# A change to a kernel

A Trainium2 kernel in raw Bass. Each change is traced through the code before it is run; then its result is given, and at the end why.

## The inputs

From the reference program:

~~~python
kernel_name = 'mk_xattn_ffn_d1_seqx_r8_f3c8b1'
~~~

The reference program's inputs, by name, type and shape:

~~~text
x: float32 [64, 64, 256]
ctx_2048: float32 [64, 64, 256]
L0_xattn_Wq: float32 [64, 64]
L0_xattn_bq: float32 [64]
L0_xattn_Wk: float32 [64, 64]
L0_xattn_bk: float32 [64]
L0_xattn_Wv: float32 [64, 64]
L0_xattn_bv: float32 [64]
L0_xattn_Wo: float32 [64, 64]
L0_xattn_bo: float32 [64]
L0_ffn_Wr: float32 [16, 256]
L0_ffn_bias: float32 [16]
L0_ffn_Wg: float32 [16, 256, 128]
L0_ffn_Wu: float32 [16, 256, 128]
L0_ffn_Wd: float32 [16, 128, 256]
L0_ffn_sWg: float32 [256, 128]
L0_ffn_sWu: float32 [256, 128]
L0_ffn_sWd: float32 [128, 256]
~~~

## The kernel

This version passes the check below. Parts that the changes do not touch are left out, as marked.

~~~python
import itertools
from contextlib import ExitStack
import concourse.bass as bass
from concourse import mybir
ALU = mybir.AluOpType
ACT = mybir.ActivationFunctionType
AX = mybir.AxisListType
F32 = mybir.dt.float32
BF16 = mybir.dt.bfloat16
I32 = mybir.dt.int32
class Step:
    def __init__(self, r, i=None, turn=4):
        self.r, self.i, self.turn = r, i, turn
    def batch(self, off=0):
        return self.r + off if self.i is None else self.turn * self.i + (self.r + off)
    def pair(self, off=0):
        h = (self.r + off) // 2
        return h if self.i is None else self.turn // 2 * self.i + h
    def mod(self, n, off=0):
        return (self.r + off) % n
    def odd_pair(self, off=0):
        return (self.r + off) // 2 % 2
    def value(self, per_batch, add):
        v = per_batch * self.r + add
        return v if self.i is None else (self.turn * per_batch) * self.i + v
    def pairs(self, off, per=1, add=0):
        v = per * ((self.r + off) // 2) + add
        return v if self.i is None else (self.turn // 2 * per) * self.i + v
    def turns(self, off, n, per, add=0):
        v = per * ((self.r + off) // n) + add
        return v if self.i is None else (self.turn // n * per) * self.i + v
    def has(self, off, n=64):
        return self.i is not None or 0 <= self.r + off < n
def wait(eng, sem, value, most=None):
    if isinstance(value, int):
        if most is not None:
            value = min(value, most)
        if value <= 0:
            return
    eng.wait_ge(sem, value)
def xattn_moe(nc, x, ctx_in, w6, bias6, rope, ident_in, w_router, b_router, w_gu, w_down,
              shared_gu, shared_down, counts, below, out):
    NB, C, T = 64, 64, 256
    P = 128
    H, D = 8, 8
    ORDER = (0, 2, 4, 6, 1, 3, 5, 7)
    NP = NB // 2
    PARTS = 3
    KR = PARTS * PARTS * D
    MROW = 96
    SCALE = float(D) ** -0.5
    EPS = 1e-5
    E, I = 16, 128
    TT = NP
    NS = 79
    SLOT_NUMBERS = 80
    ROW = T + 4
    BIG = 1024.0
    REGION = 4224
    BLANK = E * REGION
    RING = 12
    GROUP = 4
    SIZES = (4,) * 7 + (2, 2)
    GROUPS = len(SIZES)
    W = GROUP * E
    NC = GROUPS * E
    def first_of(g):
        return sum(SIZES[:g])
    def ranked(g, ops):
        return 1 + sum(16 + n for n in SIZES[:g]) + ops
    def placed(g, k):
        return ranked(g, 12 + SIZES[g] + 2 * k + 2)
    EARLY = 28
    SPOTS = ((64, 3), (64, 5), (64, 7), (65, 3), (65, 6), (66, 3), (67, 4), (68, 1), (68, 4), (68, 6), (69, 1), (69, 4),
             (69, 6), (70, 0), (70, 2), (70, 4), (70, 6), *((71, k) for k in range(8)), *((72, k) for k in range(6)))
    def slots_for(g):
        return (2 * P * first_of(g + 1) + E * (P - 1)) // P
    LATE_COPY = 28
    PLACED = [(8 * g + 17, 6) for g in range(6)] + [(62, 6), (66, 1), (69, 2)]
    slots = nc.dram_tensor("slots", (BLANK + P, ROW), F32, kind="Internal").ap()
    results = nc.dram_tensor("results", (2 * TT * P, T), F32, kind="Internal").ap()
    SLOTS = PARTS + 2 * PARTS - 1
    scratch = nc.dram_tensor("parts", (NB, SLOTS, C, T), BF16, kind="Internal").ap()
    with ExitStack() as stack:
        def sb(name, shape, dt=F32):
            return stack.enter_context(nc.sbuf_tensor(name, shape, dt))
        def psum(name):
            return stack.enter_context(nc.psum_tensor(name, [P, 512], F32))
        def sem(name):
            return stack.enter_context(nc.semaphore(name))
        X = sb("X", [P, NP, T])
        ctx_kv = sb("ctx_kv", [P, 4, T])
        ctx_k, ctx_v = ctx_kv[:, 0:2], ctx_kv[:, 2:4]
# ... lines 94 to 110 left out
        QK = sb("QK", [P, 8, H, T], BF16)
        Q = [QK[:, i] for i in range(4)]
        K = [QK[:, 4 + i] for i in range(4)]
        M = sb("M", [P, 2, 2 * H])
        Mb = sb("Mb", [P, 2, 2, 2 * H], BF16)
        Mt = sb("Mt", [4 * H, 2, P], BF16)
        wide = sb("wide", [P, 8 * ROW])
        V = [wide[:, 1024 * i:1024 * i + 1024].rearrange("p (s b h e) -> p s b h e", s=2, b=2, h=H) for i in range(2)]
        Pr = [sb(f"Pr{i}", [P, 2 * T]) for i in range(H)]
        Vcols = [wide[:, 1024 * i:1024 * i + 1024] for i in range(2)]
        O = sb("O", [P, T])
        rden = sb("rden", [P, 16])
        On = [sb(f"On{i}", [P, 2, P]) for i in range(2)]
        OT = sb("OT", [P, T])
        st2 = sb("st2", [P, 6])
        mv2 = sb("mv2", [P, 2, 2])
        vv = sb("vv", [P, 2, 4])
        newton = sb("newton", [P, 3])
        ring = sb("ring", [P, RING, ROW])
        xT_all = sb("xT_all", [P, TT, 2, P])
        xTs = [xn[:, i].rearrange("p (c n) -> p c n", c=2) for i in range(2)]
        blank = sb("blank", [P, ROW])[:]
        wr = sb("wr", [P, 2, E])
        wgu = QK[:].bitcast(F32).rearrange("p a h t -> p (a h t)").rearrange("p (e c i) -> p e c i", e=E, c=2)
        wd = sb("wd", [P, E, T])
        late = parts_sb[:].bitcast(F32)
        sgu = late[:, 0:512].rearrange("p (c i) -> p c i", c=2)
        sd = late[:, 512:768]
        cnt = sb("cnt", [P, E + TT + SLOT_NUMBERS + E * E])
        low = sb("low", [P, 2, P])
        br = sb("br", [P, E])
        LG = sb("LG", [P, TT * E])
        route_sb = sb("route_sb", [P, 6, W])
        CU = sb("CU", [P, GROUPS + 1, W])
# ... lines 145 to 150 left out
        total, n_new, le, use = [sb(name, [P, NC]) for name in ("total", "n_new", "le", "use")]
# ... lines 152 to 159 left out
        prob = On[0][:, 0, :].rearrange("p (k n) -> p k n", n=TT)
        gate = On[1][:, 1, 0:2 * TT].rearrange("p (k n) -> p k n", n=TT)
        Lm, Le = Pr[4], Pr[5]
        ids_out = sb("ids_out", [P, 8], mybir.dt.int32)
        xg = wide[:].rearrange("p (a t) -> p a t", a=8)
        sg = work[:, 0:2].rearrange("p a b t -> p a (b t)")
        aT = [work[:, 2 + i].rearrange("p b t -> p (b t)") for i in range(2)]
        ar = [OT[:, P * i:P * i + P] for i in range(2)]
        ys = [Pr[n // 2][:, T * (n % 2):T * (n % 2) + T] for n in range(8)]
        pair_in = xT_all[:, 0:24].rearrange("p (m k n) c t -> p m k n (c t)", m=3, k=2, n=4)
        bank_s = [psum(f"bank_s{i}") for i in range(3)]
        bank_st = [psum(f"bank_st{i}") for i in range(2)]
        bank_o = psum("bank_o")
        bank_a = psum("bank_a")
        bank_b = psum("bank_b")
        tile_bank = (bank_a, bank_b)
        up_bank, mid_bank, down_bank = bank_st, (bank_o, bank_s[2]), bank_s[0:2]
        taken = [((n - 11) % 16 % 3, 1)[(n - 11) % 16 == 15] for n in range(2 * H)]
        S_BANK = (taken[:H], taken[H:])
        S_BACK = [[next(d for d in range(1, 9) if taken[H * m + k - d] == taken[H * m + k]) for k in range(H)]
                  for m in range(2)]
        s_x = [sem(f"s_xin{g}") for g in range(8)]
        s_w = sem("s_w")
        s_zero = sem("s_zero")
        s_pad = sem("s_pad")
        s_padc = sem("s_padc")
        s_wd = sem("s_wd")
        s_ck = [sem(f"s_ck{i}") for i in range(2)]
        s_cv = [sem(f"s_cv{i}") for i in range(2)]
        s_ptw = [sem(f"s_ptw{i}") for i in range(4)]
        s_stk = [sem(f"s_stk{i}") for i in range(4)]
        s_mr = [sem(f"s_mr{i}") for i in range(2)]
        s_st1 = sem("s_st1")
# ... lines 193 to 212 left out
        s_exp = sem("s_exp")
# ... lines 214 to 239 left out
        s_lge = sem("s_lge")
        s_pos = sem("s_pos")
        s_ex = sem("s_ex")
        s_rt = sem("s_rt")
        s_first = sem("s_first")
        s_fill_at = sem("s_fill_at")
        s_tab = sem("s_tab")
        s_tabt = sem("s_tabt")
        s_owner = sem("s_owner")
        s_carry = sem("s_carry")
        s_const = sem("s_const")
        s_late = sem("s_late")
        s_gu = sem("s_gu")
        s_sg = sem("s_sg")
        s_ssi = sem("s_ssi")
        s_sa = sem("s_sa")
        s_sd = sem("s_sd")
        s_sx = sem("s_sx")
        s_t = sem("s_t")
        s_te = sem("s_te")
        s_g = sem("s_g")
        s_si = sem("s_si")
        s_a = sem("s_a")
        s_h = sem("s_h")
        s_he = sem("s_he")
        s_d = sem("s_d")
        s_ye = sem("s_ye")
        s_comb = sem("s_comb")
        s_hs = sem("s_hs")
        s_second = sem("s_second")
        s_stored = sem("s_stored")
# ... lines 271 to 275 left out
        FIRST, LAST = -8, 73
        DRAIN = 64
        LOOP = None
        def steps(eng, step, first=FIRST, loop=LOOP, last=LAST, turn=4):
            for b in range(first, loop[0] if loop else last):
                step(Step(b, None, turn))
            if not loop:
                return
            with eng.Fori(loop[0] // turn, loop[1] // turn) as i:
                for r in range(turn):
                    step(Step(r, i, turn))
            for b in range(loop[1], last):
                step(Step(b, None, turn))
        def implied(eng, at, sem_, value):
            if at.r < 16 or at.r >= NS:
                wait(eng, sem_, value)
        PAD = 64
        MINUS = -1.0058441162109375
        Qf, Kf = [q.bitcast(F32) for q in Q], [k.bitcast(F32) for k in K]
        STORES = {}
# ... lines 296 to 307 left out
        def held_by_stores(r):
            return sum(any(what == "store" for what, *_ in STORES[q]) for q in STORES if q <= r)
        def shared_tile(at, k):
            return SPOTS.index((at.r, k)) if (at.r, k) in SPOTS else -1
        def fill_rows(half, engine):
            _, rows = nc.values_load_multi_w_load_instructions(
                fill_at[0:1, E // 2 * half:E // 2 * (half + 1)], engines=[engine], min_val=0, max_val=BLANK - P,
                skip_runtime_bounds_check_because="a region's first row and a count of at most 4096")
            return rows
        def apart(eng):
            eng.wait_ge(s_w, 48)
        block = stack.enter_context(nc.Block())
        @block.sync
        def _(sp):
            def load_x(g):
                sp.dma_start(X[:, 4 * g:4 * g + 4, :],
                             x.rearrange("(n p) t -> p n t", p=P)[:, 4 * g:4 * g + 4, :]).then_inc(s_x[g], 16)
# ... lines 325 to 331 left out
            def alone(sem_, value):
                wait(sp, sem_, known(value))
            def known(index):
                if not isinstance(index, int):
                    sp.compute_val(index)
                return index
            def load(dst, sems, at, off, pair):
                p = at.odd_pair(off)
                sp.dma_start(dst[:, p:p + 1, :].rearrange("p a t -> p (a t)"),
                             ctx_in.rearrange("(n p) t -> n p t", p=P)[bass.ds(pair, 1), :, :]
                             .rearrange("n p t -> (n p) t")).then_inc(sems[p], 16)
            def weights(n):
                e = 4 * n
                if n == 0:
                    sp.dma_start(wr[:], w_router.rearrange("(c p) i -> p c i", p=P)).then_inc(s_wr, 16)
                    sp.dma_start(br[:], b_router).then_inc(s_wr, 16)
                if n == 1:
                    sp.dma_start(cnt[:], counts).then_inc(s_wr, 16)
                    sp.dma_start(low[:], below).then_inc(s_wr, 16)
                if n == 2:
                    sp.wait_ge(s_blank, 2)
                    sp.dma_start(slots[BLANK:BLANK + P, :], blank).then_inc(s_fill, 16)
                sp.dma_start(wd[:, e:e + 4, :], w_down[e:e + 4].rearrange("e p t -> p e t")).then_inc(s_wx, 16)
            def late_weights():
                for n in range(4):
                    sp.wait_ge(s_ptw[n], (32, 64)[n % 2] * NP // 2)
                sp.dma_start(sgu, shared_gu.rearrange("(c p) i -> p c i", p=P)).then_inc(s_late, 16)
                sp.dma_start(sd, shared_down).then_inc(s_late, 16)
            def expert_weights():
                sp.wait_ge(s_ST, H * NB)
                for e in range(0, E, 4):
                    for c in range(2):
                        sp.dma_start(wgu[:, e:e + 4, c, :],
                                     w_gu.rearrange("e (c p) i -> p e c i", p=P)[:, e:e + 4, c, :]).then_inc(s_gu, 16)
            def step(at):
                if at.i is None and at.r == -7:
                    for g in range(1, 8):
                        load_x(g)
                if at.i is None and 0 <= at.r < 4:
                    weights(at.r)
                if at.i is None and at.r == 60:
                    late_weights()
                if at.i is None and at.r == DRAIN:
                    expert_weights()
                if at.r % 2 == 0 and at.has(8):
                    pair = known(at.pair(8))
                    alone(s_proj, at.value(1, 6))
                    load(ctx_k, s_ck, at, 8, pair)
                if at.r % 2 == 0 and at.has(4):
                    pair = known(at.pair(4))
                    alone(s_vp, at.pairs(4, add=-1))
                    load(ctx_v, s_cv, at, 4, pair)
                if at.i is None and at.r == -3:
                    sp.wait_ge(s_pad, 3)
                    sp.wait_ge(s_padc, 6)
                if at.has(3):
                    batch = known(at.batch(3))
                    c = at.mod(4, 3)
                    q_written, k_written = known(at.turns(3, 4, 32, 32)), known(at.turns(3, 4, 64, 64))
                    used = known(at.value(8, 0))
                    alone(s_ptw[2 * at.odd_pair(3)], q_written)
                    alone(s_ptw[2 * at.odd_pair(3) + 1], k_written)
                    alone(s_ST, used)
                    src = scratch[bass.ds(batch, 1)].rearrange("a s c t -> (a s) (c t)")
                    for dst, slot, turn in ((Q[c], 0, 0), (K[c], PARTS, C * T)):
                        g = src[slot:slot + 1]
                        rows = [[H * T, PARTS * D], [turn, PARTS], [1, H * T]]
                        sp.dma_start(dst[0:KR].rearrange("r h t -> r (h t)"),
                                     bass.AP(tensor=g.tensor, offset=g.offset, ap=rows)).then_inc(s_stk[c], 16)
                if at.has(1):
                    if at.r in STORES and at.r < DRAIN:
                        sp.wait_ge(s_stored, held_by_stores(at.r))
                    alone(s_tme, at.value(1, 2))
                    c = at.mod(4, 1)
                    m = at.mod(2, 1)
                    sp.dma_start(Q[c][MROW:MROW + 2].rearrange("r h t -> r (h t)"), Mt[:, m, :]).then_inc(s_mr[m], 16)
                if at.has(5):
                    pair = known(at.pair(5))
                    alone(s_pt, at.value(1, 6))
                    n, qk_ = at.mod(4, 5), at.mod(2, 5)
                    dst = scratch.rearrange("(n b) s c t -> n b c s t", b=2)
                    for half in range(2):
                        to = dst[bass.ds(pair, 1), half:half + 1].rearrange("n b c s t -> (n b c) s t")
                        own = parts[C * half:C * half + C, at.odd_pair(5), qk_]
                        sp.dma_start(to[:, PARTS * qk_:PARTS * qk_ + PARTS], own).then_inc(s_ptw[n], 16)
                        if qk_:
                            sp.dma_start(to[:, 2 * PARTS:SLOTS], own[:, 0:PARTS - 1, :]).then_inc(s_ptw[n], 16)
# ... lines 419 to 422 left out
            def feed(at):
                if at.has(0, NS):
                    read = known(at.value(1, -7))
                    row = early[at.r] if at.i is None and at.r < 8 else nc.values_load(first_row[0:1, bass.ds(at.batch(), 1)], engines=[mybir.EngineType.SP],
                                         min_val=0, max_val=BLANK,
                                         skip_runtime_bounds_check_because="at most the blank tile's row by its minimum")
                    alone(s_idc, read)
                    sp.dma_start(xg[:, at.mod(8), :], slots[bass.ds(row, P), :]).then_inc(s_xg[at.mod(8)], 16)
            sp.wait_ge(s_owner, 1)
            _, early = nc.values_load_multi_w_load_instructions(
                first_row[0:1, 0:8], engines=[mybir.EngineType.SP], min_val=0, max_val=BLANK,
                skip_runtime_bounds_check_because="at most the blank tile's row by its minimum")
            sp.wait_ge(s_first, 16 * TT)
            sp.wait_ge(s_second, 16 * TT)
            sp.wait_ge(s_fill, 16 * (E + 1))
            sp.wait_ge(s_PV, 2 * NB)
            res = results[0:2 * TT * P].rearrange("(k g p n) t -> p g k n t", k=2, n=4, p=P)
            put_rows = [0] * 8
            def gather(g):
# ... lines 442 to 446 left out
                if g == 0:
                    sp.wait_ge(s_sd, EARLY)
                if g >= 3:
                    sp.wait_ge(s_comb, first_of(g - 2))
# ... lines 451 to 454 left out
            def put_out(g):
                first, end = first_of(g), first_of(g + 1)
                sp.wait_ge(s_comb, end)
                sp.dma_start(out.rearrange("(n p) t -> p n t", p=P)[:, first:end], X[:, first:end, :]).then_inc(s_o[g % 2], 16)
# ... lines 459 to 474 left out
        def _(pool):
# ... lines 476 to 491 left out
            def number(g, k):
                first = GROUP * g % RING
                if GROUP * g < LATE_COPY:
                    wait(pool, (s_second, s_first)[k], 16 * GROUP * (g - 2 if k == 0 else g + 1))
                else:
                    first = (first + GROUP * k) % RING
                    wait(pool, s_second, 16 * GROUP * (g - 2 + k))
                nc.gpsimd.iota(ring[:, first:first + GROUP, T:T + 1].bitcast(I32), pattern=[[1, GROUP], [0, 1]],
                               base=TT * P * k + GROUP * P * g, channel_multiplier=GROUP).then_inc(s_id, 1)
                numbered[0] += 1
                pool.wait_ge(s_id, numbered[0])
            def scatter(g, k, first, end):
                pool.wait_ge(s_rt, placed(g, k))
                if k == 1 and first >= LATE_COPY:
                    pool.wait_ge(s_xc, (end - LATE_COPY) // 2)
                for n in range(first, end):
                    row = (n + GROUP * k if n >= LATE_COPY else n) % RING
                    pool.indirect_dma_start(
                        out=slots, out_offset=bass.IndirectOffsetOnAxis(ap=slot[:, k, n:n + 1], axis=0),
                        in_=ring[:, row, :], in_offset=None).then_inc((s_first, s_second)[k], 16)
            def step(at):
                if at.r % 2 == 0 and at.has(-4):
                    p = at.odd_pair(-4)
                    y, t = vv[:, p, 3:4], newton[:, 0:1]
                    if at.pair(-4) % GROUP == 0:
                        wait(pool, s_second, 16 * (at.pair(-4) - RING + GROUP))
                    wait(pool, s_guess, at.pairs(-4, add=1))
                    nc.gpsimd.tensor_tensor(y, vv[:, p, 0:1], newton[:, 1:2], ALU.pow).then_inc(s_nw, 1)
                    wait(pool, s_nw, at.pairs(-4, 3, 1))
                    nc.gpsimd.tensor_tensor(t, mv2[:, p, 0:1], y, ALU.mult).then_inc(s_nw, 1)
                    wait(pool, s_nw, at.pairs(-4, 3, 2))
                    nc.gpsimd.tensor_tensor(vv[:, p, 0:1], newton[:, 2:3], t, ALU.subtract).then_inc(s_nw, 1)
                for what, g, k, first, end in STORES.get(at.r, ()):
                    if what == "number":
                        number(g, k)
                    else:
                        scatter(g, k, first, end)
                if at.r in STORES and at.r < DRAIN:
                    nc.gpsimd.memset(stored, 0.0).then_inc(s_stored, 1)
                if at.has(6):
                    p, h = at.odd_pair(6), at.mod(2)
                    wait(pool, s_rope, at.value(1, 7))
                    wait(pool, s_pt, at.value(1, 5))
                    nc.gpsimd.tensor_tensor(qk[:, h], rc[:, h], rs[:, h], ALU.add).then_inc(s_qk, 1)
                    wait(pool, s_ptw[at.mod(4, 6)], at.turns(6, 4, 64 if h else 32))
                    nc.gpsimd.tensor_tensor(parts[:, p, h, 0, :], rc[:, h], rs[:, h], ALU.add).then_inc(s_p1, 1)
                    wait(pool, s_p1, at.value(1, 7))
                    nc.gpsimd.tensor_tensor(rest[:, h], qk[:, h], parts[:, p, h, 0, :], ALU.subtract).then_inc(s_r1, 1)
                    nc.gpsimd.tensor_tensor(parts[:, p, h, 1, :], qk[:, h], parts[:, p, h, 0, :],
                                            ALU.subtract).then_inc(s_p2, 1)
                if at.has(2):
                    c = at.mod(2)
                    wait(pool, s_red, at.value(8, 24))
                    wait(pool, s_TM, at.value(1, 1))
                    nc.gpsimd.tensor_tensor(Mb[:, c, 0, :], M[:, c, :], newton[:, 2:3].to_broadcast([P, 2 * H]),
                                            ALU.subtract).then_inc(s_hi, 1)
                    wait(pool, s_hi, at.value(1, 3))
                    nc.gpsimd.tensor_tensor(Mb[:, c, 1, :], M[:, c, :], Mb[:, c, 0, :],
                                            ALU.subtract).then_inc(s_msp, 1)
                if at.has(6):
                    p, h = at.odd_pair(6), at.mod(2)
                    wait(pool, s_p2, at.value(1, 7))
                    nc.gpsimd.tensor_tensor(parts[:, p, h, 2, :], rest[:, h], parts[:, p, h, 1, :],
                                            ALU.subtract).then_inc(s_pt, 1)
# ... lines 556 to 558 left out
            def put(at):
                if at.has(-4, NS):
                    wait(pool, s_ye, at.value(1, -3))
                    pool.indirect_dma_start(
                        out=results, out_offset=bass.IndirectOffsetOnAxis(
                            ap=ids_out[:, at.mod(8, -4):at.mod(8, -4) + 1], axis=0),
                        in_=ys[at.mod(8, -4)], in_offset=None,
                        bounds_check=2 * TT * P - 1, oob_is_err=False).then_inc(s_put[at.mod(8, -4)], 16)
            steps(pool, put, 0, None, NS + 4)
        @block.scalar
        def _(act):
            act.wait_ge(s_mv1, 4)
            nc.scalar.activation(std1[:, 0:4], mv1[:, 0:4, 1], ACT.Sqrt, bias=eps[:, 0:1]).then_inc(s_std1, 1)
            fills = []
            def shared_silu(n):
                wait(act, s_sa, n - 1)
                wait(act, s_sg, n + 1)
                nc.scalar.activation(sg[:, n % 2, 0:I], up_bank[n % 2][:, 0:I], ACT.Silu).then_inc(s_ssi, 1)
            def step(at):
                if at.i is None and at.r == -5:
                    act.wait_ge(s_pad, 3)
                    for i in range(1, 4):
                        nc.scalar.activation(Qf[i][PAD:P], Qf[0][PAD:P], ACT.Copy).then_inc(s_padc, 1)
                        nc.scalar.activation(Kf[i][PAD:P], Kf[0][PAD:P], ACT.Copy).then_inc(s_padc, 1)
                if at.i is None and at.r == -2:
                    act.wait_ge(s_mv1, NP)
                    nc.scalar.activation(std1[:, 4:NP], mv1[:, 4:NP, 1], ACT.Sqrt, bias=eps[:, 0:1]).then_inc(s_std1, 1)
                for k in range(H):
                    if at.has(0):
                        wait(act, s_ST, at.value(8, k + 1))
                        if k % 4 == 0:
                            wait(act, s_PV, at.value(2, -1 + k // 4))
                        nc.scalar.activation(Pr[k][:], bank_st[k % 2][:], ACT.Exp, scale=SCALE).then_inc(s_exp, 1)
                    if k == 1 and at.r % 2 == 0 and at.has(6):
                        p, pair = at.odd_pair(6), at.pair(6)
# ... lines 594 to 599 left out
                    if k == 6 and at.r % 2 == 0 and at.has(-4):
# ... lines 601 to 604 left out
                        nc.scalar.activation(ring[:, at.pair(-4) % RING, 0:T], X[:, bass.ds(at.pair(-4), 1), :].rearrange("p a t -> p (a t)"),
                                             ACT.Identity, scale=vv[:, p, 3:4], bias=vv[:, p, 0:1]).then_inc(s_xs, 1)
                    if k == 7 and at.r in (65, 66):
                        first = (LATE_COPY + 2 * (at.r - 65)) % RING
# ... lines 609 to 645 left out
            act.wait_ge(s_ex, 1)
            nc.scalar.activation(Le[:], Lm[:], ACT.Exp).then_inc(s_ex, 1)
            nc.scalar.activation(prob[:, 0, :], prob[:, 1, :], ACT.Exp).then_inc(s_ex, 1)
            def tile(at, n, base):
                if at.has(0, n):
# ... lines 651 to 654 left out
                if at.has(-3, n):
                    if at.i is None and at.r == 3:
                        act.wait_ge(s_sd, EARLY)
                    implied(act, at, s_d, at.value(1, base - 4))
                    wait(act, s_h, at.value(1, base - 2))
                    nc.scalar.activation(aT[at.mod(2, -3)][:, 0:P], mid_bank[at.mod(2, -3)][:, 0:P],
                                         ACT.Copy).then_inc(s_he, 1)
                if at.has(-1, n):
                    if at.i is None and at.r == 1:
                        act.wait_ge(s_sa, EARLY)
                    implied(act, at, s_a, at.value(1, base - 2))
                    wait(act, s_g, at.value(1, base))
                    nc.scalar.activation(sg[:, at.mod(2, -1), 0:I], up_bank[at.mod(2, -1)][:, 0:I],
                                         ACT.Silu).then_inc(s_si, 1)
            steps(act, lambda at: tile(at, NS, 0), 0, None, NS + 3)
            act.wait_ge(s_a, NS)
# ... lines 671 to 673 left out
        def _(dve):
# ... lines 675 to 679 left out
            def stats(first, end):
                for p in range(first, end + 1):
                    if p < end:
                        if p % 4 == 0 or p == first:
                            dve.wait_ge(s_x[p // 4], 16)
                        wait(dve, s_mv1, p - 1)
                        nc.vector.bn_stats(st1[:, p % 2, :], X[:, p, :]).then_inc(s_st1, 1)
                    if p > first:
                        dve.wait_ge(s_st1, p)
                        nc.vector.bn_aggr(mv1[:, p - 1, :], st1[:, (p - 1) % 2, :]).then_inc(s_mv1, 1)
            def scales(first, end):
                dve.wait_ge(s_std1, 1 if first == 0 else 2)
                nc.vector.reciprocal(rstd1[:, first:end], std1[:, first:end]).then_inc(s_rc1, 1)
                dve.wait_ge(s_rc1, 1 if first == 0 else 2)
                nc.vector.scalar_tensor_tensor(shift1[:, first:end], mv1[:, first:end, 0], -1.0,
                                               rstd1[:, first:end], ALU.mult, ALU.mult).then_inc(s_rstd1, 1)
            stats(0, 4)
            dve.wait_ge(s_w, 48)
# ... lines 698 to 702 left out
            def then(ins):
                done[0] += 1
                ins.then_inc(s_rt, 1)
                dve.wait_ge(s_rt, done[0])
            def by_expert(t):
                return t[:].rearrange("p (n e) -> p n e", e=E)
            def over_experts(v, n=TT):
                return v.rearrange("p (n o) -> p n o", o=1).to_broadcast([P, n, E])
            def numbers(size):
                return cnt[:, 0:E].rearrange("p (o e) -> p o e", o=1).to_broadcast([P, size, E])
            def by_group(v):
                return v.rearrange("p (g e) -> p g e", e=E)
            def in_groups(v):
                return v.rearrange("p (o e) -> p o e", o=1).to_broadcast([P, GROUPS, E])
            def constants():
                nc.vector.memset(ones, 1.0)
                nc.vector.memset(n_f[:, 0:E], 0.0)
                nc.vector.memset(end[:, 0:1], 0.0)
                nc.vector.memset(at_row[:, NC:NC + 1], float(BLANK))
                nc.vector.memset(by_group(slope[:, 0])[:, :, 0:E - 1], 1.0)
                nc.vector.memset(by_group(slope[:, 0])[:, :, E - 1:E], 1.0 - E)
                nc.vector.memset(CU[:, 0, 0:E], 0.0).then_inc(s_const, 1)
                nc.vector.tensor_scalar(base, cnt[:, 0:E], 1024.0, float(REGION), ALU.add, ALU.mult).then_inc(s_const, 1)
                dve.wait_ge(s_const, 3)
                nc.vector.tensor_copy(tile_no[:, 1:2], tile_no[:, 0:1].bitcast(I32))
                nc.vector.tensor_copy(CU[0:1, 0, 0:E], base[0:1]).then_inc(s_rt, 1)
# ... lines 729 to 767 left out
            DUE = {(60, 5): (6, range(0, 2)), (60, 7): (6, range(2, 4)), (61, 1): (6, range(4, 6)),
# ... lines 769 to 774 left out
            SPREAD = {(0, 6): (0,), (0, 7): (1,), (1, 0): (2,), (1, 1): (3,), (1, 6): (4,), (1, 7): (5,),
                      (2, 1): (6,), (2, 6): (7,), (2, 7): (8,), (3, 0): (9,), (3, 1): (10,), (3, 7): (11,),
                      (4, 1): (12,), (4, 6): (13,), (4, 7): (14,), (5, 0): (15,), (5, 7): (16, 17), (6, 0): (18, 19)}
            def due(at, k):
                if (at.r, k) in DUE:
                    return DUE[at.r, k]
                for g in range(6):
                    if (at.r - 12 - 8 * g, k) in SPREAD:
                        return g, SPREAD[at.r - 12 - 8 * g, k]
                return 0, ()
            def shared_products(n, first, end):
                if first <= n - 1 < end:
                    j = n - 1
                    wait(dve, s_sd, j - 1)
                    wait(dve, s_ssi, j + 1)
                    nc.vector.tensor_tensor(aT[j % 2][:, 0:P], sg[:, j % 2, 0:I], up_bank[j % 2][:, I:2 * I],
                                            ALU.mult).then_inc(s_sa, 1)
                if first <= n - 3 < end:
                    j = n - 3
                    wait(dve, s_sd, j + 1)
                    nc.vector.tensor_tensor(X[:, j, :], X[:, j, :], down_bank[j % 2][:, 0:T],
                                            ALU.add).then_inc(s_sx, 1)
            def tables(n):
                wait(dve, s_tab, n)
                if n == 0:
                    dve.wait_ge(s_carry, 1)
                    dve.wait_ge(s_const, 3)
                    op = nc.vector.tensor_tensor(by_group(total[:]), by_group(bank_a[:, 256 - NC:256]), in_groups(base),
                                                 ALU.subtract)
                if n == 1:
                    nc.vector.tensor_copy(fill_at, bank_a[:, 256 - E:256]).then_inc(s_fill_at, 1)
                    op = nc.vector.tensor_scalar(n_i[:], total[:], float(P - 1), None, ALU.add)
                if n == 2:
                    op = nc.vector.tensor_scalar(n_i[:], n_i[:], 7, None, ALU.logical_shift_right)
                if n == 3:
                    op = nc.vector.tensor_copy(n_f[:, E:E + NC], n_i[:])
                if n == 4:
                    op = nc.vector.tensor_tensor(n_new[:], n_f[:, E:E + NC], n_f[:, 0:NC], ALU.subtract)
                if n == 5:
                    op = nc.vector.tensor_tensor_scan(end[:, 1:NC + 1], ones.to_broadcast([P, NC]), n_new[:], 0.0, ALU.mult,
                                                      ALU.add)
                if n == 6:
                    nc.vector.tensor_scalar(le[:], end[:, 1:NC + 1], tile_no[:, 1:2], None, ALU.is_le)
                    op = nc.vector.tensor_tensor(use[:], n_f[:, 0:NC], end[:, 0:NC], ALU.subtract)
                if n == 7:
                    op = nc.vector.scalar_tensor_tensor(by_group(at_row[:, 0:NC]), by_group(use[:]), float(P), in_groups(base),
                                                        ALU.mult, ALU.add)
                if n == 8:
                    op = nc.vector.tensor_tensor(slope[:, 1], at_row[:, 1:NC + 1], at_row[:, 0:NC], ALU.subtract)
                if n == 9:
                    op = nc.vector.tensor_tensor(taken_by[:], slope[:],
                                                 le[:].rearrange("p (o c) -> p o c", o=1).to_broadcast([P, 2, NC]), ALU.mult)
                if n == 10:
                    op = nc.vector.tensor_reduce(tab_f[:, 0:2], taken_by[:], AX.X, ALU.add)
                if n == 11:
                    op = nc.vector.scalar_tensor_tensor(tab_f[:, 1:2], tile_no[:, 1:2], float(P), tab_f[:, 1:2],
                                                        ALU.mult, ALU.add)
                if n == 12:
                    op = nc.vector.tensor_scalar(tab_f[:, 1:2], tab_f[:, 1:2], float(BLANK), None, ALU.min)
                op.then_inc(s_tab, 1)
            TABLES = {(69, 5): (0, 1, 2, 3), (69, 7): (4, 5, 6), (70, 1): (7, 8, 9), (70, 3): (10, 11, 12)}
            def variance(pair):
                wait(dve, s_mv2, pair + 1)
                nc.vector.tensor_scalar(vv[:, pair % 2, 0:1], mv2[:, pair % 2, 1:2], EPS, None, ALU.add).then_inc(s_guess, 1)
            rest_of_pairs = {-6: (4, 6), -5: (6, 14), -4: (14, 23), -3: (23, NP)}
            def step(at):
                for k in range(H):
# ... lines 842 to 876 left out
                    if k == 4 and at.has(6):
# ... lines 878 to 882 left out
                        nc.vector.scalar_tensor_tensor(rs[:, h, :], bank_b[:, T:2 * T], bias[:, 2 * h + 1:2 * h + 2],
                                                       tab[:, 1, :], ALU.add, ALU.mult).then_inc(s_rope, 1)
                    if k == 5 and at.has(-1):
                        o = bank_a[:, 0:T].rearrange("p (a j e) -> p a j e", a=2, e=32)[:, :, :, 0:2 * D + 2]
# ... lines 887 to 895 left out
                        nc.vector.tensor_tensor(
# ... lines 897 to 899 left out
                            .to_broadcast([P, 2, H // 2, 2, D]),
                            ALU.mult).then_inc(s_On, 1)
                    n = shared_tile(at, k)
                    shared_products(n, 0, EARLY)
# ... lines 904 to 911 left out
                    if (at.r, k) == (71, 1):
                        dve.wait_ge(s_PV, 2 * NB)
                        dve.wait_ge(s_BT, NP)
                        nc.vector.tensor_tensor(prob[:, 1, :], m1[:, 1, :], m1[:, 0, :], ALU.subtract)
# ... lines 916 to 922 left out
            def product(at, n, base):
                if at.has(-1, n):
                    implied(dve, at, s_h, at.value(1, base - 2))
                    wait(dve, s_si, at.value(1, base))
                    nc.vector.tensor_tensor(ar[at.mod(2, -1)][:], sg[:, at.mod(2, -1), 0:I],
                                            up_bank[at.mod(2, -1)][:, I:2 * I], ALU.mult).then_inc(s_a, 1)
            def slot_products(at):
                product(at, NS, 0)
                if at.has(-1, NS):
                    wait(dve, s_put[at.mod(8, -1)], at.turns(-1, 8, 16))
                    nc.vector.tensor_copy(ids_out[:, at.mod(8, -1):at.mod(8, -1) + 1],
                                          xg[:, at.mod(8, -1), T:T + 1].bitcast(I32)).then_inc(s_idc, 1)
                if at.has(-4, NS):
                    wait(dve, s_d, at.value(1, -3))
                    implied(dve, at, s_put[at.mod(8, -4)], at.turns(-4, 8, 16))
                    nc.vector.tensor_copy(ys[at.mod(8, -4)], down_bank[at.mod(2)][:, 0:T]).then_inc(s_ye, 1)
            def gates(n):
                dve.wait_ge(s_ex, 3)
# ... lines 941 to 953 left out
            def combine(g, j):
                k, n = j // SIZES[g], j % SIZES[g]
                p = first_of(g) + n
                if j == 0:
                    dve.wait_ge(s_y[g % 3], 32 * (g // 3 + 1))
                    dve.wait_ge(s_sx, first_of(g + 1))
                if k == 1:
                    dve.wait_ge(s_hs, p + 1)
                nc.vector.scalar_tensor_tensor(X[:, p, :], pair_in[:, g % 3, k, n, :], gate[:, k, p:p + 1], X[:, p, :],
                                               ALU.mult, ALU.add).then_inc((s_hs, s_comb)[k], 1)
            def step_of_slots(at):
                slot_products(at)
                if 12 <= at.r < 18:
                    gates(at.r - 12)
                g, j = (at.r - 33) // 8, (at.r - 33) % 8
                if 0 <= g < 6:
                    combine(g, j)
                if at.r >= 80:
                    for j in range(2 * (at.r - 80), 2 * (at.r - 79)):
                        combine(6, j)
# ... lines 974 to 983 left out
        def _(pe):
            pe.wait_ge(s_wd, 32)
            pe.wait_ge(s_w, 48)
            nc.tensor.matmul(bank_a[:, 0:1], w[:, 5, :], bias[:, 5:6], start=True, stop=True).then_inc(s_bo, 1)
            pe.wait_ge(s_beff, 1)
            def held(at, bank, main):
                for sem_, value, most in ((main,) if at.i is not None else (main, *readers(at, bank))):
                    wait(pe, sem_, value, most)
            def readers(at, bank):
                even = at.r % 2 == 0
                if bank is bank_a:
                    return ((s_tme, at.value(1, 1), NB), (s_On, at.value(1, -1), NB),
                            (s_Ve, at.pairs(0 if even else 1, add=1), NP))
                last, norm = (-4, -8) if even else (-3, -7)
                return ((s_rope, at.value(1, 6), NB), (s_BTe, at.pairs(last, add=1), NP),
                        (s_x2, at.pairs(-4 if even else -5, add=1), NP),
                        (s_xte, at.pairs(norm if even else -7, add=1), NP), (s_lge, at.pairs(norm, add=1), NP))
            def shared_matmuls(n, first, end):
                if first <= n < end:
                    wait(pe, s_sa, n - 1)
                    wait(pe, s_xte, n + 1)
                    for u in range(2):
                        for c in range(2):
                            last = nc.tensor.matmul(up_bank[n % 2][:, I * u:I * u + I], sgu[:, c, I * u:I * u + I],
                                                    xT_all[:, n, c, :], start=(c == 0), stop=(c == 1))
                    last.then_inc(s_sg, 1)
                if first <= n - 2 < end:
                    j = n - 2
                    wait(pe, s_sa, j + 1)
                    wait(pe, s_sx, j - 1)
                    nc.tensor.matmul(down_bank[j % 2][:, 0:T], aT[j % 2][:, 0:P], sd[:],
                                     start=True, stop=True).then_inc(s_sd, 1)
            def values(at, group):
                off = -group
                wait(pe, s_exp, at.value(8, 8 * off + 4 * group + 4))
                if group == 0:
                    wait(pe, s_Ve, at.pairs(0, add=1))
                    wait(pe, s_Oe, at.value(1, 0))
                b = at.mod(2, off)
                for chunk in range(2):
                    for j in range(4):
                        first = 32 * (H * (2 * chunk + b) + 2 * j + group) - (D + 1) * group
                        last = nc.tensor.matmul(bank_o[32 * j:32 * j + 32, 0:T],
                                                Vcols[at.odd_pair(off)][:, first:first + 32],
                                                Pr[4 * group + j][:, T * chunk:T * chunk + T],
                                                start=(group == 0 and chunk == 0), stop=(group == 1 and chunk == 1))
                last.then_inc(s_PV, 1)
            def step(at):
                even = at.r % 2 == 0
                for k in range(H):
# ... lines 1034 to 1057 left out
                    if at.has(0):
                        c = at.mod(4)
                        if k == 0:
                            m = at.mod(2)
                            v = 16 * (at.r // 2 + 1)
                            wait(pe, s_mr[m], v if at.i is None else 32 * at.i + v)
                        wait(pe, s_exp, at.value(8, k - 1))
                        for s in range(2):
                            last = nc.tensor.matmul(bank_st[k % 2][:, T * s:T * s + T],
# ... lines 1067 to 1069 left out
                    if not even and k == 1 and at.has(-3):
                        held(at, bank_b, (s_BTe, at.pairs(-3, add=1), NP))
                        nc.tensor.matmul(bank_b[:, 0:T], w[:, 5, :], OT[:], start=True, stop=True).then_inc(s_WO, 1)
                    if even and k == 2 and at.has(-6):
                        if at.i is None and at.r == 6:
# ... lines 1075 to 1128 left out
                    if g >= 0:
                        cols = E * SIZES[g]
                        wait(pe, s_rt, ranked(g, 12 + SIZES[g]))
                        held(at, bank_a, (s_On, at.value(1, 0), NB))
                        nc.tensor.matmul(bank_a[:, 0:cols], low[:, 0, :], MM[:, 0:cols], start=True, stop=False)
                        nc.tensor.matmul(bank_a[:, 0:cols], low[:, 1, :], CU[:, g, 0:cols], start=False,
                                         stop=True).then_inc(s_pos, 1)
                        if g == GROUPS - 1:
                            nc.tensor.matmul(bank_a[:, 256 - NC:256], low[:, 1, :], CU[:, 1:GROUPS + 1, 0:E],
                                             start=True, stop=True).then_inc(s_carry, 1)
                    if (at.r, k) == (70, 5):
                        pe.wait_ge(s_tab, 13)
                        for c in range(2):
                            last = nc.tensor.matmul(bank_a[0:1, P * (2 + c):P * (3 + c)], tab_f[:, c:c + 1], ident[:],
                                                    start=True, stop=True)
                        last.then_inc(s_tabt, 1)
                    n = shared_tile(at, k)
                    if n == 0:
                        pe.wait_ge(s_late, 32)
                        pe.wait_ge(s_exp, H * NB)
                        pe.wait_ge(s_red, H * NB)
                    shared_matmuls(n, 0, EARLY)
            pe.wait_ge(s_bo, 2)
            pe.wait_ge(s_zero, 7)
            steps(pe, step)
            pe.wait_ge(s_owner, 1)
            def tile(at, n, base, load, gate_up, down):
                if at.has(0, n):
                    rows_ = load(at)
                    if at.has(-1, n):
                        wait(pe, s_te, at.value(1, base))
                    for c in range(2):
                        last = nc.tensor.transpose(tile_bank[at.mod(2)][:, P * c:P * c + P],
                                                   rows_[:, P * c:P * c + P], ident[:])
                    last.then_inc(s_t, 1)
                if at.has(-1, n):
                    m = at.mod(2, -1)
                    implied(pe, at, s_te, at.value(1, base))
                    if at.i is None and at.r == 1:
                        pe.wait_ge(s_sa, EARLY)
                        pe.wait_ge(s_gu, 16 * 8)
                    weights = gate_up(at)
# ... lines 1171 to 1174 left out
                if at.has(-2, n):
                    m = at.mod(2, -2)
                    implied(pe, at, s_he, at.value(1, base - 3))
                    wait(pe, s_a, at.value(1, base - 1))
                    nc.tensor.transpose(mid_bank[m][:, 0:P], ar[m][:], ident[:]).then_inc(s_h, 1)
                if at.has(-4, n):
                    m = at.mod(2, -4)
                    if at.i is None and at.r == 4:
                        pe.wait_ge(s_sx, EARLY)
                        pe.wait_ge(s_wx, 16 * 4)
                    implied(pe, at, s_ye, at.value(1, base - 5))
# ... lines 1186 to 1190 left out
            def slot_rows(at):
                wait(pe, s_xg[at.mod(8)], at.turns(0, 8, 16, 16))
                return xg[:, at.mod(8), :]
            def slot_gate_up(at):
                e = expert_of(at, -1)
                if at.i is None:
                    apart(pe)
                return lambda c: wgu[:, bass.ds(e, 1), c, :].rearrange("p a i -> p (a i)")
            def slot_down(at):
                key = (at.i is None, at.r - 4)
                e = expert[key] if key in expert else expert_of(at, -4)
                if at.i is None:
                    apart(pe)
                return wd[:, bass.ds(e, 1), :].rearrange("p a t -> p (a t)")
            def expert_of(at, off):
                e = nc.values_load(owner[0:1, bass.ds(at.batch(off), 1)], engines=[mybir.EngineType.PE],
                                   min_val=0, max_val=E - 1,
                                   skip_runtime_bounds_check_because="a count of experts, at most E - 1 by its minimum")
                expert[(at.i is None, at.r + off)] = e
                return e
# ... lines 1211 to 1216 left out
def kernel(**inputs):
# ... lines 1218 to 1220 left out
    H, D, T = 8, 8, 256
    x = np.ascontiguousarray(np.asarray(inputs["x"]).reshape(4096, T))
    ctx = np.ascontiguousarray(np.asarray(inputs["ctx_2048"]).reshape(4096, T))
    def by_channel(a, turn=0):
        v = np.asarray(a).reshape(H, D, *np.asarray(a).shape[1:])
        return np.roll(v, -turn, axis=1).swapaxes(0, 1).reshape(np.asarray(a).shape)
# ... lines 1227 to 1232 left out
    ang = np.arange(T, dtype=np.float32)[None, :] * np.tile(freq, 2)[:, None]
    sign = np.where(np.arange(D) < D // 2, -1.0, 1.0).astype(np.float32)[:, None]
    one = np.stack([np.cos(ang), np.sin(ang) * sign], axis=1).astype(np.float32)
    rope = np.tile(np.repeat(one, H, axis=0), (2, 1, 1))
    arrays = {"x_dram": x, "ctx_dram": ctx, "w6": np.ascontiguousarray(w6),
              "bias6": np.ascontiguousarray(np.tile(b6, (2, 1))), "rope": np.ascontiguousarray(rope),
              "ident_dram": np.eye(128, dtype=np.float32)}
    m = {n: np.asarray(inputs["L0_ffn_" + n]) for n in ("Wr", "bias", "Wg", "Wu", "Wd", "sWg", "sWu", "sWd")}
    E, P = 16, 128
# ... lines 1242 to 1244 left out
    arrays |= {
        "w_router": np.ascontiguousarray(m["Wr"].T), "b_router": np.tile(m["bias"][None], (P, 1)),
        "w_gu": np.concatenate([m["Wg"], m["Wu"]], axis=2), "w_down": np.ascontiguousarray(m["Wd"]),
        "s_gu": np.concatenate([m["sWg"], m["sWu"]], axis=1), "s_down": np.ascontiguousarray(m["sWd"]),
        "counts": np.tile(counts, (P, 1)), "below": below,
    }
    nc = bacc.Bacc("TRN2", target_bir_lowering=False, num_devices=1)
    args = [nc.dram_tensor(n, a.shape, mybir.dt.from_np(a.dtype), kind="ExternalInput").ap() for n, a in arrays.items()]
    out = nc.dram_tensor("out", (4096, T), F32, kind="ExternalOutput").ap()
# ... lines 1254 to 1257 left out
~~~

## The check

Each version is built for the chip and then run in the instruction-level simulator with its race detector on. The run must end, and the outputs must be finite and agree with the reference within bounds. A version can fail by a data race, a semaphore race, a deadlock, NaN or inf, wrong values, a read of memory that it has not written, or a refusal by the build. The simulator fills memory that was never written with NaN and refuses most reads of bytes that still belong to an earlier tile.

## Change 1, to the kernel above

~~~diff
--- before.py
+++ after.py
@@ -71,10 +71,12 @@
     def placed(g, k):
         return ranked(g, 12 + SIZES[g] + 2 * k + 2)
     EARLY = 28
-    SPOTS = ((64, 3), (64, 5), (64, 7), (65, 3), (65, 6), (66, 3), (67, 4), (68, 1), (68, 4), (68, 6), (69, 1), (69, 4),
-             (69, 6), (70, 0), (70, 2), (70, 4), (70, 6), *((71, k) for k in range(8)), *((72, k) for k in range(6)))
+    SPOTS = ((62, 3), (62, 6), (63, 3), (63, 6), (64, 3), (64, 5), (64, 7), (65, 3), (65, 6), (66, 3), (67, 4), (68, 1),
+             (68, 4), (68, 6), (69, 1), (69, 4), (69, 6), (70, 0), (70, 2), (70, 4), (70, 6),
+             *((71, k) for k in range(8)), *((72, k) for k in range(2)))
     def slots_for(g):
         return (2 * P * first_of(g + 1) + E * (P - 1)) // P
+    BY_EXP = 4
     LATE_COPY = 28
     PLACED = [(8 * g + 17, 6) for g in range(6)] + [(62, 6), (66, 1), (69, 2)]
     slots = nc.dram_tensor("slots", (BLANK + P, ROW), F32, kind="Internal").ap()
@@ -126,6 +128,7 @@
         mv2 = sb("mv2", [P, 2, 2])
         vv = sb("vv", [P, 2, 4])
         newton = sb("newton", [P, 3])
+        ratio = sb("ratio", [P, 3, I])
         ring = sb("ring", [P, RING, ROW])
         xT_all = sb("xT_all", [P, TT, 2, P])
         xTs = [xn[:, i].rearrange("p (c n) -> p c n", c=2) for i in range(2)]
@@ -174,6 +177,7 @@
         bank_b = psum("bank_b")
         tile_bank = (bank_a, bank_b)
         up_bank, mid_bank, down_bank = bank_st, (bank_o, bank_s[2]), bank_s[0:2]
+        shared_up, shared_down_bank = bank_s[0:2], [bank_s[2][:, T * i:T * i + T] for i in range(2)]
         taken = [((n - 11) % 16 % 3, 1)[(n - 11) % 16 == 15] for n in range(2 * H)]
         S_BANK = (taken[:H], taken[H:])
         S_BACK = [[next(d for d in range(1, 9) if taken[H * m + k - d] == taken[H * m + k]) for k in range(H)]
@@ -252,6 +256,7 @@
         s_gu = sem("s_gu")
         s_sg = sem("s_sg")
         s_ssi = sem("s_ssi")
+        s_ratio = sem("s_ratio")
         s_sa = sem("s_sa")
         s_sd = sem("s_sd")
         s_sx = sem("s_sx")
@@ -573,7 +578,10 @@
             def shared_silu(n):
                 wait(act, s_sa, n - 1)
                 wait(act, s_sg, n + 1)
-                nc.scalar.activation(sg[:, n % 2, 0:I], up_bank[n % 2][:, 0:I], ACT.Silu).then_inc(s_ssi, 1)
+                if n < BY_EXP:
+                    nc.scalar.activation(sg[:, n % 2, 0:I], shared_up[n % 2][:, 0:I], ACT.Exp, scale=-1.0).then_inc(s_ssi, 1)
+                else:
+                    nc.scalar.activation(sg[:, n % 2, 0:I], shared_up[n % 2][:, 0:I], ACT.Silu).then_inc(s_ssi, 1)
             def step(at):
                 if at.i is None and at.r == -5:
                     act.wait_ge(s_pad, 3)
@@ -787,12 +795,22 @@
                     j = n - 1
                     wait(dve, s_sd, j - 1)
                     wait(dve, s_ssi, j + 1)
-                    nc.vector.tensor_tensor(aT[j % 2][:, 0:P], sg[:, j % 2, 0:I], up_bank[j % 2][:, I:2 * I],
-                                            ALU.mult).then_inc(s_sa, 1)
+                    if j < BY_EXP:
+                        nc.vector.tensor_scalar(ratio[:, 0], sg[:, j % 2, 0:I], 1.0, None, ALU.add).then_inc(s_ratio, 1)
+                        dve.wait_ge(s_ratio, 3 * j + 1)
+                        nc.vector.reciprocal(ratio[:, 1], ratio[:, 0]).then_inc(s_ratio, 1)
+                        dve.wait_ge(s_ratio, 3 * j + 2)
+                        nc.vector.tensor_tensor(ratio[:, 2], ratio[:, 1], shared_up[j % 2][:, 0:I], ALU.mult).then_inc(s_ratio, 1)
+                        dve.wait_ge(s_ratio, 3 * j + 3)
+                        nc.vector.tensor_tensor(aT[j % 2][:, 0:P], ratio[:, 2], shared_up[j % 2][:, I:2 * I],
+                                                ALU.mult).then_inc(s_sa, 1)
+                    else:
+                        nc.vector.tensor_tensor(aT[j % 2][:, 0:P], sg[:, j % 2, 0:I], shared_up[j % 2][:, I:2 * I],
+                                                ALU.mult).then_inc(s_sa, 1)
                 if first <= n - 3 < end:
                     j = n - 3
                     wait(dve, s_sd, j + 1)
-                    nc.vector.tensor_tensor(X[:, j, :], X[:, j, :], down_bank[j % 2][:, 0:T],
+                    nc.vector.tensor_tensor(X[:, j, :], X[:, j, :], shared_down_bank[j % 2],
                                             ALU.add).then_inc(s_sx, 1)
             def tables(n):
                 wait(dve, s_tab, n)
@@ -1004,14 +1022,14 @@
                     wait(pe, s_xte, n + 1)
                     for u in range(2):
                         for c in range(2):
-                            last = nc.tensor.matmul(up_bank[n % 2][:, I * u:I * u + I], sgu[:, c, I * u:I * u + I],
+                            last = nc.tensor.matmul(shared_up[n % 2][:, I * u:I * u + I], sgu[:, c, I * u:I * u + I],
                                                     xT_all[:, n, c, :], start=(c == 0), stop=(c == 1))
                     last.then_inc(s_sg, 1)
                 if first <= n - 2 < end:
                     j = n - 2
                     wait(pe, s_sa, j + 1)
                     wait(pe, s_sx, j - 1)
-                    nc.tensor.matmul(down_bank[j % 2][:, 0:T], aT[j % 2][:, 0:P], sd[:],
+                    nc.tensor.matmul(shared_down_bank[j % 2], aT[j % 2][:, 0:P], sd[:],
                                      start=True, stop=True).then_inc(s_sd, 1)
             def values(at, group):
                 off = -group
@@ -1145,7 +1163,6 @@
                     n = shared_tile(at, k)
                     if n == 0:
                         pe.wait_ge(s_late, 32)
-                        pe.wait_ge(s_exp, H * NB)
                         pe.wait_ge(s_red, H * NB)
                     shared_matmuls(n, 0, EARLY)
             pe.wait_ge(s_bo, 2)
~~~

### Trace

1. The hunks, in order.
 - SPOTS gains (62,3), (62,6), (63,3), (63,6) and loses (72,2) to (72,5). BY_EXP = 4.
 - `ratio` [P,3,128] F32 is new in SBUF.
 - `shared_up` = bank_s[0:2]. `shared_down_bank` = the two 256-column halves of bank_s[2].
 - Semaphore s_ratio is new.
 - `shared_silu` reads shared_up, with Exp at scale -1 for n < 4.
 - `shared_products` gets a four-instruction chain for j < 4, and its add reads shared_down_bank.
 - `shared_matmuls` writes shared_up and shared_down_bank.
 - The PE wait `s_exp, H * NB` at n == 0 is removed.

2. Spot count. Old: 17 + 8 + 6 = 31. New: 21 + 8 + 2 = 31. Tiles 0 to 27 need n up to 27 + 3 = 30, so 31 entries fit. Index 21 is (71,0), 28 is (71,7) and 30 is (72,1), before LAST = 73. The add of j = 27 falls at n = 30. The count agrees.

3. Do the early spots find their inputs? SP issues `late_weights` at r == 60, and its s_ptw waits concern writes issued at r <= 58. PE at (62,3) waits s_late >= 32. Tile 0 needs s_xte >= 1, met long before. PE also waits s_red >= 512. Pool's step 61 waits `at.value(8, 24)` = 8·61 + 24 = 512, so batch 63's reductions are due around step 61. DVE's exact place for them is in left-out step lines. Nothing printed makes them depend on a later PE instruction.

4. Does bank_s still hold scores when shared_up is written? The s_red >= 512 wait at n == 0 stands, and all 8·64 reductions are the last readers of bank_s that the printed names show. `sg` and `aT` lie in `work`, whose definition is left out; its use cannot be judged beyond that same wait.

5. The removed wait on s_exp protected bank_st, the former shared up bank. The next new user is the slot phase. `values` group 1 at r = 64 waits s_exp at 8·64 - 8 + 4 + 4 = 512, and PE reaches slot gate/up only later. The removal is covered.

6. The DVE chain. j = 0 waits s_ratio 1, 2, 3; j = 3 waits 10, 11, 12. Each write precedes its waited read. `ratio[:, 0]` is rewritten for j + 1 only after the reciprocal that read it was waited for. `ratio[:, 2]` is read by the last multiply without a local wait afterwards, but the next write follows `wait(dve, s_sd, ...)` only loosely: for j = 1 that value is 0. The multiply of j = 0 and the write of ratio[:, 2] for j = 1 are on one in-order queue with several waited instructions between. The waits on `s_ratio` 4 and 5 for j = 1 are for Vector instructions issued after that multiply, so they cover its read; this is a write after a read. Each multiply takes at most one PSUM input, so the operands are legal. The arithmetic is x / (1 + exp(-x)), which is silu.

7. Handshake on shared_up. PE for n waits s_sa >= n - 1, so product n - 2, the last reader of bank n % 2, is done. Product j waits s_ssi >= j + 1, so ScalarE has finished reading that bank. First trips: PE n = 0 at (62,3), Exp then signals s_ssi 1, DVE product 0 at (62,6) signals s_sa 1, PE n = 2 at (63,3) needs s_sa >= 1. No cycle appears here.

8. Handshake on the down output. Before, tiles j and j + 1 lay in two banks, bank_s[0] and bank_s[1]. Now both lie in bank_s[2], in columns 0:256 and 256:512, on all 128 partitions. PE down j waits `s_sa, j + 1` and `s_sx, j - 1`. Take j = 10, issued at n = 12: s_sa >= 11 and s_sx >= 9. s_sx >= 9 means adds 0 to 8 are done; add 9 need not be.

9. Is add 9 ordered against down 10 some other way? DVE runs at n = 12: product 11 (waits s_sd >= 10 and s_ssi >= 12), then add 9 (waits s_sd >= 10). Product 10 ran at n = 11, before add 9, so s_sa >= 11 says nothing of add 9. s_sd >= 10 is down 0 to 9, so it does not hold add 9 behind down 10. Silu 11 waits s_sg >= 12, signalled at PE's n = 11, also before down 10. Neither side orders the pair: TensorE writes columns 0:256 of bank_s[2] while VectorE may read columns 256:512 of it. The same holds for j = 1 (s_sx >= 0) and for j = 27.

10. Does it matter that the bytes differ? The Trainium skill's page on PSUM says that a TensorE write with a VectorE read in the same bank and quadrant collides even at disjoint columns, and that guards must go by bank. Here each access covers all four quadrants. The has_written clear is harmless, since each down is a single matmul with start=True.

11. Slot phase on the same banks. Slot 1's transpose into mid_bank[1] = bank_s[2] waits s_a >= 2, produced by DVE after its early shared adds. down_bank waits s_sx >= EARLY. up_bank follows s_sa >= 28. These are covered.

12. Tiles 28 to 31 after the slots. Shared up 28 now writes bank_s[0], where slot 78's down result lies. PE's last printed knowledge is `s_ye` at 82 - 5 = 77, so slots 77 and 78 may be unread. shared_matmuls(28) waits only s_sa >= 27 and s_xte >= 29, both long met. Formerly this write went to bank_st, whose reader was covered by s_a >= 79, and down 28 was preceded by s_sa >= 29. Whether a wait on s_ye stands before the late loop is in left-out lines (1211 to 1216); this is a second possible race of the same kind, not a certain one.

13. Weighing. Counts, the ratio chain, the removed wait and the early inputs hold on the printed lines. Step 9 gives a pair of accesses to one PSUM bank with no order between them, repeated for each tile, and step 12 a possible overwrite. Neither blocks progress, so a hang is unlikely to come first. The uncertainty is whether the detector counts accesses by bank or by byte, and what the left-out waits hold. The forecast is a data race of the PSUM bank kind on bank_s[2].

Verdict before the run: it fails with a data race (chance of passing: 27 in 100).

### Result

The version failed with a data race.

~~~text
PsumBankConflict: PSUM bank conflict (core 0): DVE READ(bank_s2) and the earlier PE WRITE(bank_s2) both use PSUM bank 2, partitions 0-31, and nothing orders them: the earlier instruction is PE instruction #3686 and engine DVE is only synchronized with PE instructions through #3669.
Prior Instruction I-16910 :  PE Matmult wait:S[s_sa]>=2 out=[dt.float32@bank_s2_set+256:[[512, 128], [1, 256]]] in=[dt.float32@parts_sb_set+512:[[1536, 128], [1, 256]], dt.float32@work_set+1536:[[2048, 128], [1, 128]]] start_tensor_calc=True stop_tensor_calc=True tile_size=(128, 128) tile_position=(0, 0)  update:S[s_sd]++1
Current Instruction I-8821 : DVE TensorTensor wait:S[s_sd]>=1 out=[dt.float32@X_set:[[8192, 128], [1, 256]]] in=[dt.float32@X_set:[[8192, 128], [1, 256]], dt.float32@bank_s2_set:[[512, 128], [1, 256]]] op=AluOpType.add  update:S[s_sx]++1
~~~

## Trying a fix

Step 9 found it, at `j = 1`: PE #3686 is down 1 in `bank_s2` (+256), unordered with add 0; DVE knows PE only through #3669. `s_sx >= j` orders every pair. Step 12's likely overwrite is mended too: late ups return to `bank_st`.

~~~diff
--- before.py
+++ after.py
@@ -178,5 +178,6 @@
         tile_bank = (bank_a, bank_b)
         up_bank, mid_bank, down_bank = bank_st, (bank_o, bank_s[2]), bank_s[0:2]
-        shared_up, shared_down_bank = bank_s[0:2], [bank_s[2][:, T * i:T * i + T] for i in range(2)]
+        shared_up = [(bank_s if n < EARLY else bank_st)[n % 2] for n in range(TT)]
+        shared_down_bank = [bank_s[2][:, T * i:T * i + T] for i in range(2)]
         taken = [((n - 11) % 16 % 3, 1)[(n - 11) % 16 == 15] for n in range(2 * H)]
         S_BANK = (taken[:H], taken[H:])
@@ -580,7 +581,7 @@
                 wait(act, s_sg, n + 1)
                 if n < BY_EXP:
-                    nc.scalar.activation(sg[:, n % 2, 0:I], shared_up[n % 2][:, 0:I], ACT.Exp, scale=-1.0).then_inc(s_ssi, 1)
+                    nc.scalar.activation(sg[:, n % 2, 0:I], shared_up[n][:, 0:I], ACT.Exp, scale=-1.0).then_inc(s_ssi, 1)
                 else:
-                    nc.scalar.activation(sg[:, n % 2, 0:I], shared_up[n % 2][:, 0:I], ACT.Silu).then_inc(s_ssi, 1)
+                    nc.scalar.activation(sg[:, n % 2, 0:I], shared_up[n][:, 0:I], ACT.Silu).then_inc(s_ssi, 1)
             def step(at):
                 if at.i is None and at.r == -5:
@@ -801,10 +802,10 @@
                         nc.vector.reciprocal(ratio[:, 1], ratio[:, 0]).then_inc(s_ratio, 1)
                         dve.wait_ge(s_ratio, 3 * j + 2)
-                        nc.vector.tensor_tensor(ratio[:, 2], ratio[:, 1], shared_up[j % 2][:, 0:I], ALU.mult).then_inc(s_ratio, 1)
+                        nc.vector.tensor_tensor(ratio[:, 2], ratio[:, 1], shared_up[j][:, 0:I], ALU.mult).then_inc(s_ratio, 1)
                         dve.wait_ge(s_ratio, 3 * j + 3)
-                        nc.vector.tensor_tensor(aT[j % 2][:, 0:P], ratio[:, 2], shared_up[j % 2][:, I:2 * I],
+                        nc.vector.tensor_tensor(aT[j % 2][:, 0:P], ratio[:, 2], shared_up[j][:, I:2 * I],
                                                 ALU.mult).then_inc(s_sa, 1)
                     else:
-                        nc.vector.tensor_tensor(aT[j % 2][:, 0:P], sg[:, j % 2, 0:I], shared_up[j % 2][:, I:2 * I],
+                        nc.vector.tensor_tensor(aT[j % 2][:, 0:P], sg[:, j % 2, 0:I], shared_up[j][:, I:2 * I],
                                                 ALU.mult).then_inc(s_sa, 1)
                 if first <= n - 3 < end:
@@ -1023,5 +1024,5 @@
                     for u in range(2):
                         for c in range(2):
-                            last = nc.tensor.matmul(shared_up[n % 2][:, I * u:I * u + I], sgu[:, c, I * u:I * u + I],
+                            last = nc.tensor.matmul(shared_up[n][:, I * u:I * u + I], sgu[:, c, I * u:I * u + I],
                                                     xT_all[:, n, c, :], start=(c == 0), stop=(c == 1))
                     last.then_inc(s_sg, 1)
@@ -1029,5 +1030,5 @@
                     j = n - 2
                     wait(pe, s_sa, j + 1)
-                    wait(pe, s_sx, j - 1)
+                    wait(pe, s_sx, j)
                     nc.tensor.matmul(shared_down_bank[j % 2], aT[j % 2][:, 0:P], sd[:],
                                      start=True, stop=True).then_inc(s_sd, 1)
~~~

Down j now follows add j - 1, which waits only for down j - 1 and follows product j + 1, whose inputs come from earlier PE spots; no printed cycle appears. Tiles 28 to 31 use the up banks of the passing version, and their downs follow `s_sa >= 29`, after the slot copies. The remaining risk is a left-out DVE wait on later PE work, or another fault behind this one. Chance of passing: 82 in 100.

The patched version passed the check.

The pass confirms that `wait(pe, s_sx, j)` cures the reported race; the patched version was not run on a chip. It gives up overlap of down j with add j - 1. Returning late ups to `bank_st` takes back that part of the change for tiles 28 to 31. That hunk rested on left-out lines and is not proven, since no run tested it alone. A PE wait for `s_ye` at `NS` before shared up 28 was another place, if the slot steps all precede it.

## Why change 1 failed

The deciding rule, in the message and on the Trainium skill's PSUM page, is that between two engines ordering is owed per bank and quadrant, not per byte. In the first passing kernel `wait(pe, s_sx, j - 1)` was enough, because `down_bank[j % 2]` gave adjacent tiles separate banks.

A chip could be harmed too if the two accesses overlap in time: for such an overlap that page reports a collision error and wrong read data even for disjoint columns.

The trace in hindsight. The forecast was right. Step 9 decided it, after step 8 laid out the shared bank. The result settles step 13's doubt whether the detector counts by bank: it does.

Step 12's second race, shared up 28 overwriting slot 78's result in `bank_s[0]`, stays open. It rested on left-out lines, and no run tested it alone. The patched version removes that placement, since ups from `EARLY` on return to `bank_st`, while all shared downs stay in `bank_s[2]`.

Steps 3 and 4 rested on left-out DVE step lines and on the unseen definition of `work`.

To carry over. When two alternating PSUM outputs are packed from separate banks into halves of one bank, recheck the writer's lag behind the reader: where both halves lie in the same quadrants and nothing else orders the accesses, a wait that allowed one unread tile must become one that allows none.
